# A change to a kernel

A Trainium2 kernel in Tile. Each change is traced through the code before it is run; then its result is given, and at the end why.

## The inputs

From the reference program:

~~~python
kernel_name = 'mk_decoder_preln_d1_seqx_r4_c810b8'
~~~

The reference program's inputs, by name, type and shape:

~~~text
x: float32 [4, 512, 512]
ctx_512: float32 [4, 512, 128]
L0_attn_w_norm: float32 [512]
L0_attn_W_in: float32 [2576, 512]
L0_attn_w_conv: float32 [1024, 1, 4]
L0_attn_dt_bias: float32 [16]
L0_attn_A_log: float32 [16]
L0_attn_W_h2i: float32 [1024, 16]
L0_attn_W_out: float32 [512, 1024]
L0_ffn_gate_w: float32 [512, 16]
L0_ffn_expert_bias: float32 [16]
L0_ffn_shared_gate_w: float32 [512, 256]
L0_ffn_shared_up_w: float32 [512, 256]
L0_ffn_shared_down_w: float32 [256, 512]
L0_ffn_experts_gate_up: float32 [16, 512, 512]
L0_ffn_experts_down: float32 [16, 256, 512]
~~~

## The kernel

This version passes the check below.

~~~python
from collections import deque
from contextlib import ExitStack
import concourse.bass as bass
import concourse.tile as tile
from concourse import mybir
from concourse.bass import ts
from concourse.masks import make_identity
from concourse._compat import with_exitstack
F32 = mybir.dt.float32
I32 = mybir.dt.int32
AF = mybir.ActivationFunctionType
ALU = mybir.AluOpType
AX = mybir.AxisListType
PSUM = bass.MemoryType.PSUM
P = 128
B, L, D = 4, 512, 512
NT = B * L // P
TB = L // P
DC = D // P
DI = 1024
IC = DI // P
H, NS = 16, 16
SC = H * NS // P
KW = 4
OX, ODT, OB = DI, 2 * DI, 2 * DI + H
OC = OB + H * NS
TOTAL = OC + H * NS
KV, G, HD = 8, 4, 16
E, F = 16, 256
FC = F // P
NB = 2 * NT + E - 1
WR = DC * 2 * F + FC * D
EMPTY = 65536.0
ROWS = B * L + P
NW = 3
SL = 32
NQ = 3
LN_EPS = 1e-5
RMS_EPS = 1.1920929e-07
@with_exitstack
def decoder_layer(ctx: ExitStack, tc: tile.TileContext, a: dict, out: bass.AP):
    nc = tc.nc
    ctx.enter_context(tc.manual_schedule(engines={mybir.EngineType.PE}))
    cpool = ctx.enter_context(tc.tile_pool(name="const", bufs=1))
    stat = ctx.enter_context(tc.tile_pool(name="stat", bufs=2))
    ident = cpool.tile([P, P], F32, name="ident")
    make_identity(nc, ident)
    eps_ln = cpool.tile([P, 1], F32, name="eps_ln")
    nc.vector.memset(eps_ln, LN_EPS)
    eps_rms = cpool.tile([P, 1], F32, name="eps_rms")
    nc.vector.memset(eps_rms, RMS_EPS)
    one = cpool.tile([P, 1], F32, name="one")
    nc.vector.memset(one, 1.0)
    res = cpool.tile([P, NT, D], F32, name="res")
    x_t = a["x"].rearrange("b (j p) d -> p (b j) d", p=P)
    for j in range(TB):
        nc.sync.dma_start(out=res[:, j, :], in_=x_t[:, j, :])
    h_d = tc.dram_tile([ROWS, D], F32, name="h_d")
    def power(dst, src, eps):
        nc.scalar.activation(dst, src, AF.Sqrt, bias=eps)
        nc.vector.reciprocal(dst, dst)
    def norm_parts(b, tag):
        mv = stat.tile([P, TB, 2], F32, tag=f"mv{tag}", name=f"mv{tag}{b}")
        rstd = stat.tile([P, TB], F32, tag=f"rstd{tag}", name=f"rstd{tag}{b}")
        def part(j):
            st = stat.tile([P, 6], F32, tag="bn", bufs=3, name=f"bn{tag}{b}_{j}")
            nc.vector.bn_stats(out=st, in_=res[:, b * TB + j, :])
            nc.vector.bn_aggr(out=mv[:, j, :], in_=st)
        return (mv, rstd), part, lambda: power(rstd, mv[:, :, 1], eps_ln)
    def norm_stats(b, tag):
        stats, part, last = norm_parts(b, tag)
        for j in range(TB):
            part(j)
        last()
        return stats
    def normed(eng, dst, src, mv, rstd, j):
        eng.tensor_scalar(
            dst, src, mv[:, j, 0:1], rstd[:, j : j + 1], ALU.subtract, ALU.mult
        )
    psums = ExitStack()
    psums.enter_context(
        tc.manual_schedule(engines={mybir.EngineType.DVE, mybir.EngineType.Activation})
    )
    p_mm = psums.enter_context(tc.tile_pool(name="p_mm", bufs=3, space=PSUM))
    p_sc = psums.enter_context(tc.tile_pool(name="p_sc", bufs=2, space=PSUM))
    p_av = psums.enter_context(tc.tile_pool(name="p_av", bufs=1, space=PSUM))
    def bank(name, shape=(P, L)):
        return p_mm.tile(list(shape), F32, tag="mm", name=name)
    MM, TR = 0.86, 0.6
    DVE_US = 1.7
    ENG = mybir.EngineType
    class Lagged:
        def __init__(self):
            self.now = 0
            self.todo = {ENG.DVE: deque(), ENG.Activation: deque()}
        def add(self, *items):
            left = list(items)
            def push():
                if left:
                    eng, us, fn = left[0]
                    self.todo[eng].append((self.now + 1, us, fn, push, left))
            push()
            return lambda: not left
        def run(self, eng, budget):
            q = self.todo[eng]
            while q and q[0][0] <= self.now and budget > 0:
                _, us, fn, push, left = q.popleft()
                fn()
                left.pop(0)
                push()
                budget -= us
        def step(self, dve=DVE_US, act=9.0):
            self.now += 1
            self.run(ENG.Activation, act)
            self.run(ENG.DVE, dve)
    lag = Lagged()
    def until(*tests):
        while not all(t() for t in tests):
            yield None
    ssm_pools = ExitStack()
    wp = ssm_pools.enter_context(tc.tile_pool(name="ssm_w", bufs=1, side="right"))
    sp = ssm_pools.enter_context(tc.tile_pool(name="ssm_s", bufs=1, side="right"))
    wn = wp.tile([P, DC], F32, name="wn")
    nc.scalar.dma_start(out=wn, in_=a["w_norm"])
    dtb = wp.tile([P, SC], F32, name="dtb")
    nega = wp.tile([P, SC], F32, name="nega")
    wcv = wp.tile([P, IC, KW], F32, name="wcv")
    W_D, W_X, W_Z, W_B, W_C = 0, SC, SC + IC, SC + 2 * IC, 2 * SC + 2 * IC
    win = wp.tile([P, 3 * SC + 2 * IC, DC, P], F32, name="win")
    wout = wp.tile([P, IC, D], F32, name="wout")
    wh2i = wp.tile([P, IC // G, P], F32, name="wh2i")
    def load_win(eng, lo, n):
        eng.dma_start(out=win[:, lo : lo + n], in_=a["w_in"][:, lo : lo + n])
    load_win(nc.scalar, W_D, 1)
    load_win(nc.scalar, W_D + 1, 1)
    nc.scalar.dma_start(out=dtb, in_=a["dt_bias"])
    nc.scalar.dma_start(out=nega, in_=a["A_log"])
    nc.scalar.dma_start(out=wcv, in_=a["w_conv"])
    for lo, n in (
        (W_X, 1), (W_X + 1, 1), (W_X + 2, 2), (W_Z, 2), (W_B, 1), (W_C, 1), (W_X + 4, 4),
        (W_Z + 2, 2), (W_B + 1, 1), (W_C + 1, 1), (W_Z + 4, 4),
    ):
        load_win(nc.sync, lo, n)
    nc.sync.dma_start(out=wh2i, in_=a["w_h2i"])
    nc.sync.dma_start(out=wout, in_=a["w_out"].rearrange("(c p) d -> p c d", p=P))
    for b in range(1, B):
        nc.sync.dma_start(out=res[:, ts(b, TB), :], in_=x_t[:, ts(b, TB), :])
    hw = DI // H
    hmean = wp.tile([P, SL], F32, name="hmean")
    nc.gpsimd.memset(hmean, 0.0)
    for i in range(P // hw):
        nc.gpsimd.memset(hmean[i * hw : (i + 1) * hw, ts(i, NS)], 0.5 / hw)
    hsel = wp.tile([P, SC, H], F32, name="hsel")
    nc.gpsimd.memset(hsel, 0.5)
    for s in range(SC):
        base = s * P
        nc.gpsimd.affine_select(
            out=hsel[:, s], in_=hsel[:, s], compare_op=ALU.is_ge, fill=0.0,
            base=base, pattern=[[-NS, H]], channel_multiplier=1,
        )
        nc.gpsimd.affine_select(
            out=hsel[:, s], in_=hsel[:, s], compare_op=ALU.is_ge, fill=0.0,
            base=NS - 1 - base, pattern=[[NS, H]], channel_multiplier=-1,
        )
    hsum = wp.tile([P, SC, G, SL], F32, name="hsum")
    nc.gpsimd.memset(hsum, 0.0)
    for g in range(G):
        nc.gpsimd.tensor_copy(hsum[:, :, g, 0:H], hsel)
    ssm_of = {}
    def ssm_stats(bs):
        n = len(bs)
        mv, r, rn, t = (
            wp.tile([P, n, TB] + k, F32, name=f"{name}{bs[0]}")
            for name, k in (("smv", [2]), ("sr", []), ("srn", []), ("st", []))
        )
        for i, b in enumerate(bs):
            for j in range(TB):
                st = stat.tile([P, 6], F32, tag="bn", bufs=3, name=f"bns{b}_{j}")
                nc.vector.bn_stats(out=st, in_=res[:, b * TB + j, :])
                nc.vector.bn_aggr(out=mv[:, i, j, :], in_=st)
        power(r, mv[:, :, :, 1], eps_ln)
        nc.vector.tensor_mul(t, r, r)
        nc.vector.tensor_mul(t, t, mv[:, :, :, 1])
        power(rn, t, eps_rms)
        nc.vector.tensor_mul(rn, rn, r)
        nc.vector.tensor_mul(t, r, mv[:, :, :, 0])
        nc.vector.tensor_scalar_add(r, r, 1.0)
        for i, b in enumerate(bs):
            ssm_of[b] = mv[:, i], rn[:, i], r[:, i], t[:, i]
    xns = {}
    def ssm_normed(b, j):
        if b >= B or j >= TB:
            return
        mv, ms, r1, mr = ssm_of[b]
        r = res[:, b * TB + j, :]
        xn = sp.tile([P, D], F32, tag="xn", bufs=2, name=f"xn{b}_{j}")
        normed(nc.vector if b == 0 else nc.gpsimd, xn, r, mv, ms, j)
        nc.gpsimd.tensor_scalar(
            r, r, r1[:, j : j + 1], mr[:, j : j + 1], ALU.mult, ALU.subtract
        )
        xns[b, j] = xn
    def ssm(b):
        xnT = sp.tile([P, DC, L], F32, tag="xnT", name=f"xnT{b}")
        for j in range(TB):
            xn = xns.pop((b, j))
            pt = bank(f"ptx{b}_{j}", (P, DC, P))
            for c in range(DC):
                nc.tensor.transpose(pt[:, c, :], xn[:, ts(c, P)], ident)
            nc.vector.tensor_tensor(
                xnT[:, :, ts(j, P)], pt,
                wn.unsqueeze(2).to_broadcast([P, DC, P]), ALU.mult,
            )
            ssm_normed(b, j + 2)
            yield TR
        def project(piece, name):
            pm = bank(name)
            for c in range(DC):
                nc.tensor.matmul(
                    pm, lhsT=win[:, piece, c, :], rhs=xnT[:, c, :],
                    start=(c == 0), stop=(c == DC - 1),
                )
                if c == 1:
                    yield 2 * MM
            return pm
        dts, das, lts = [], [], []
        for s in range(SC):
            pd = yield from project(W_D + s, f"pd{b}_{s}")
            lt = sp.tile([P, L], F32, tag="xs", bufs=4, name=f"lt{b}_{s}")
            nc.scalar.activation(lt, pd, AF.Abs, bias=dtb[:, s : s + 1])
            nc.scalar.activation(lt, lt, AF.Exp, scale=-1.0)
            dt = sp.tile([P, L], F32, tag=f"dt{s}", name=f"dt{b}_{s}")
            nc.vector.tensor_scalar(dt, pd, dtb[:, s : s + 1], 0.0, ALU.add, ALU.max)
            dts.append(dt)
            lts.append(lt)
            das.append(sp.tile([P, L], F32, tag=f"da{s}", name=f"da{b}_{s}"))
            yield 2 * MM
        def log():
            for lt in lts:
                nc.scalar.activation(lt, lt, AF.Ln, bias=one)
        def plus():
            for dt, lt in zip(dts, lts):
                nc.vector.tensor_add(dt, dt, lt)
        def decay():
            for s in range(SC):
                nc.scalar.activation(das[s], dts[s], AF.Exp, scale=nega[:, s : s + 1])
        stepped = lag.add(
            (ENG.Activation, 4.0, log), (ENG.DVE, 1.4, plus), (ENG.Activation, 1.4, decay)
        )
        zg = sp.tile([P, IC, L], F32, tag="zg", name=f"zg{b}")
        gated = []
        def gate(i):
            pz = yield from project(W_Z + i, f"pz{b}_{i}")
            z = zg[:, i, :]
            nc.scalar.activation(z, pz, AF.Tanh, scale=0.5)
            gated.append(lag.add((
                ENG.DVE, 0.75,
                lambda: nc.vector.scalar_tensor_tensor(z, z, 1.0, pz, ALU.add, ALU.mult),
            )))
            yield 2 * MM
        def convolve(i, xss):
            px = yield from project(W_X + i, f"px{b}_{i}")
            xc = sp.tile([P, L], F32, tag="xc", bufs=3, name=f"xc{b}_{i}")
            nc.scalar.activation(xc, px, AF.Copy, scale=wcv[:, i, KW - 1 : KW])
            def taps():
                for d in range(1, KW):
                    nc.vector.scalar_tensor_tensor(
                        xc[:, d:], px[:, : L - d], wcv[:, i, KW - 1 - d : KW - d],
                        xc[:, d:], ALU.mult, ALU.add,
                    )
            def tanh():
                xs = sp.tile([P, L], F32, tag="xs", bufs=4, name=f"xs{b}_{i}")
                nc.scalar.activation(xs, xc, AF.Tanh, scale=0.5)
                xss.append(xs)
            def silu():
                xs = xss[i % G]
                nc.vector.scalar_tensor_tensor(xs, xs, 1.0, xc, ALU.add, ALU.mult)
            done = lag.add(
                (ENG.DVE, 2.25, taps), (ENG.Activation, 0.65, tanh), (ENG.DVE, 0.7, silu)
            )
            yield 2 * MM
            return done
        hcs = []
        for s in range(SC):
            xss, done = [], []
            for i in range(s * G, (s + 1) * G):
                done.append((yield from convolve(i, xss)))
                if i == 0:
                    yield from until(stepped)
                if len(done) > 2:
                    yield from until(done[-3])
            if b == 0 and s == 1:
                ssm_stats(range(1, B))
            yield from gate(2 * s)
            yield from gate(2 * s + 1)
            yield from until(*done)
            pm = bank(f"pxm{b}_{s}")
            for g in range(G):
                nc.tensor.matmul(
                    pm[ts(g, SL), :], lhsT=hmean, rhs=xss[g], start=True, stop=True
                )
            u = dts[s]
            nc.vector.tensor_mul(u, pm, u)
            yield MM
            pb = yield from project(W_B + s, f"pb{b}_{s}")
            nc.vector.tensor_mul(u, pb, u)
            yield 2 * MM
            hc = sp.tile([P, L], F32, tag=f"hc{s}", name=f"hc{b}_{s}")
            nc.vector.tensor_tensor_scan(hc, das[s], u, 0.0, ALU.mult, ALU.add)
            pc = yield from project(W_C + s, f"pc{b}_{s}")
            nc.vector.tensor_mul(hc, pc, hc)
            hcs.append(hc)
            yield 2 * MM
        for i in range(2 * SC, IC):
            yield from gate(i)
        py = bank(f"py{b}")
        for s in range(SC):
            nc.tensor.matmul(
                py, lhsT=hsum[:, s].rearrange("p g n -> p (g n)"), rhs=hcs[s],
                start=(s == 0), stop=(s == SC - 1),
            )
        y = sp.tile([P, L], F32, tag="y", name=f"y{b}")
        nc.scalar.copy(y, py)
        yield 2 * MM
        yield from until(*gated)
        for i in range(0, IC, 2):
            pis = [bank(f"pi{b}_{i + n}") for n in range(2)]
            for n in range(2):
                g = (i + n) % G
                nc.tensor.matmul(
                    pis[n], lhsT=wh2i[g * SL : g * SL + H, i // G, :],
                    rhs=y[g * SL : g * SL + H, :], start=True, stop=True,
                )
            for n in range(2):
                nc.vector.tensor_mul(zg[:, i + n, :], pis[n], zg[:, i + n, :])
            yield MM
        for j in range(2):
            ssm_normed(b + 1, j)
        for j in range(TB):
            po = bank(f"po{b}_{j}", (P, D))
            for i in range(IC):
                nc.tensor.matmul(
                    po, lhsT=zg[:, i, ts(j, P)], rhs=wout[:, i, :],
                    start=(i == 0), stop=(i == IC - 1),
                )
                if i % 2 == 1 and i < IC - 1:
                    yield 2 * MM
            r = res[:, b * TB + j, :]
            nc.vector.tensor_add(r, po, r)
            yield 2 * MM
    SSM_US = TB * TR + (3 * SC + 2 * IC + 2 * TB) * DC * MM + (SC + 2 + IC // 2) * MM
    att_pools = ExitStack()
    ap = att_pools.enter_context(tc.tile_pool(name="att_1", bufs=1))
    s2 = att_pools.enter_context(tc.tile_pool(name="att_2", bufs=2))
    qps, kts, vas = [], [], []
    for n in range(NQ):
        qp = ap.tile([P, TB, G, SL], F32, name=f"qp{n}")
        nc.gpsimd.memset(qp, 0.0)
        qps.append(qp)
        kt = ap.tile([P, L], F32, name=f"kt{n}")
        nc.gpsimd.memset(kt, 1.0)
        kts.append(kt)
    for n in range(2):
        va = ap.tile([P, TB, KV, SL], F32, name=f"va{n}")
        nc.gpsimd.memset(va, 0.0)
        nc.gpsimd.memset(va[:, :, :, HD : HD + 1], 1.0)
        vas.append(va)
    units = [(b, v) for b in range(B) for v in range(KV)]
    NU = len(units)
    STEPS = 2 * TB
    q_stats = {}
    def load_values(b):
        cs = ap.tile([P, TB, KV * HD], F32, tag="cs", name=f"cs{b}")
        nc.sync.dma_start(out=cs, in_=a["ctx"][b].rearrange("(j p) e -> p j e", p=P))
        for j in range(TB):
            nc.gpsimd.tensor_copy(
                vas[b % 2][:, j, :, 0:HD], cs[:, j, :].rearrange("p (v d) -> p v d", d=HD)
            )
    def load_keys(i):
        b, v = units[i]
        for g in range(G):
            nc.sync.dma_start(
                out=kts[i % NQ][g * SL : g * SL + HD, :], in_=a["ctx_t"][b, ts(v, HD), :]
            )
    def norm_queries(i):
        b, v = units[i]
        mv, rstd = q_stats[b]
        for j in range(TB):
            normed(
                nc.gpsimd, qps[i % NQ][:, j, :, 0:HD],
                res[:, b * TB + j, ts(v, G * HD)].rearrange("p (g d) -> p g d", d=HD),
                mv, rstd, j,
            )
    def queries(i, tag):
        pt = bank(f"pt{tag}{i}")
        for j in range(TB):
            nc.tensor.transpose(
                pt[:, ts(j, P)], qps[i % NQ][:, j].rearrange("p g s -> p (g s)"), ident
            )
        qT = s2.tile([P, L], F32, tag=f"qT{tag}", name=f"qT{tag}{i}")
        nc.scalar.copy(qT, pt)
        return qT
    def maxima(i, qT, step):
        j, g0 = step // 2, 2 * (step % 2)
        ps = p_sc.tile([P, 2, L], F32, tag="sc", name=f"pm{i}_{step}")
        for g in (g0, g0 + 1):
            nc.tensor.matmul(
                ps[:, g - g0, :],
                lhsT=qT[g * SL : g * SL + HD, ts(j, P)],
                rhs=kts[i % NQ][g * SL : g * SL + HD, :],
                start=True, stop=True,
            )
        nc.vector.tensor_reduce(
            qps[i % NQ][:, j, g0 : g0 + 2, HD], ps, AX.X, ALU.max, negate=True
        )
    def weights(i, qT, ex, step):
        c, g0 = step // 2, 2 * (1 - step % 2)
        ps = p_sc.tile([P, 2, L], F32, tag="sc", name=f"pw{i}_{step}")
        for g in (g0, g0 + 1):
            rows = slice(g * SL, g * SL + HD + 1)
            nc.tensor.matmul(
                ps[:, g - g0, :], lhsT=kts[i % NQ][rows, ts(c, P)], rhs=qT[rows, :],
                start=True, stop=True,
            )
        nc.scalar.activation(ex[:, g0 : g0 + 2, :], ps, AF.Exp, scale=1.0 / HD**0.5)
    def values(i, pav, ex, c):
        b, v = units[i]
        for g in range(G):
            nc.tensor.matmul(
                pav[ts(g, SL), :], lhsT=vas[b % 2][:, c, v, :], rhs=ex[:, g, :],
                start=(c == 0), stop=(c == TB - 1),
            )
    def finish(i, av):
        b, v = units[i]
        pt = bank(f"ptv{i}", (P, TB * G, SL))
        for j in range(TB):
            nc.tensor.transpose(
                pt[:, ts(j, G), :].rearrange("p g s -> p (g s)"), av[:, ts(j, P)], ident
            )
        rs = s2.tile([P, TB * G], F32, tag="rs", name=f"rs{i}")
        nc.vector.reciprocal(rs, pt[:, :, HD])
        o = s2.tile([P, TB * G, HD], F32, tag="o", name=f"o{i}")
        nc.vector.tensor_tensor(
            o, pt[:, :, 0:HD], rs.unsqueeze(2).to_broadcast([P, TB * G, HD]), ALU.mult
        )
        r = res[:, ts(b, TB), ts(v, G * HD)]
        nc.gpsimd.tensor_add(r, r, o.rearrange("p (j g) d -> p j (g d)", g=G))
    ffn = {}
    def open_ffn():
        ssm_pools.close()
        hp_ = ctx.enter_context(tc.tile_pool(name="ffn_h", bufs=1, side="right"))
        ffn["hp"] = hp_
        ffn["hT"] = hp_.tile([P, DC, NT * P], F32, name="hT")
        ffn["lgt"] = hp_.tile([P, NT, E], F32, name="lgt")
        gw = ffn["gw"] = hp_.tile([P, DC, E], F32, name="gw")
        nc.sync.dma_start(out=gw, in_=a["gate_w"].rearrange("(c p) e -> p c e", p=P))
        ebias = ffn["ebias"] = hp_.tile([P, E], F32, name="ebias")
        nc.sync.dma_start(out=ebias, in_=a["expert_bias"].partition_broadcast(P))
        gu = ffn["gu"] = hp_.tile([P, DC, 2 * F], F32, name="gus")
        nc.sync.dma_start(
            out=gu[:, :, 0:F], in_=a["shared_gate_w"].rearrange("(c p) f -> p c f", p=P)
        )
        nc.sync.dma_start(
            out=gu[:, :, F:], in_=a["shared_up_w"].rearrange("(c p) f -> p c f", p=P)
        )
        zero = hp_.tile([P, D], F32, tag="hn", bufs=2, name="zero")
        nc.gpsimd.memset(zero, 0.0)
        for rows in (h_d, out):
            nc.sync.dma_start(out=rows[ts(NT, P), :], in_=zero)
        dn = ffn["dn"] = hp_.tile([P, FC, D], F32, name="dns")
        nc.sync.dma_start(out=dn, in_=a["shared_down_w"].rearrange("(c p) d -> p c d", p=P))
    hns = {}
    def ffn_normed(b, j, eng):
        if j >= TB:
            return
        tt = b * TB + j
        hn = ffn["hp"].tile([P, D], F32, tag="hn", bufs=2, name=f"hn{tt}")
        normed(eng, hn, res[:, tt, :], *ffn["stats"], j)
        hns[tt] = hn
    def ffn_start(b):
        ffn["stats"], part, last = norm_parts(b, "f")
        return lag.add(
            *[(ENG.DVE, 0.9, lambda j=j: part(j)) for j in range(TB)], (ENG.DVE, 0.2, last)
        )
    def ffn_first(b, eng):
        for j in range(2):
            ffn_normed(b, j, eng)
    def ffn_input(b, bank, eng, bank_l=None):
        hp_, hT, lgt, gw = ffn["hp"], ffn["hT"], ffn["lgt"], ffn["gw"]
        pl = bank_l(f"pl{b}", (P, TB, E)) if bank_l else None
        def logits(j):
            nonlocal pl
            if pl is None:
                pl = bank(f"pl{b}", (P, TB, E))
            for c in range(DC):
                nc.tensor.matmul(
                    pl[:, j, :], lhsT=hT[:, c, ts(b * TB + j, P)], rhs=gw[:, c, :],
                    start=(c == 0), stop=(c == DC - 1),
                )
        for j in range(TB):
            tt = b * TB + j
            hn = hns.pop(tt)
            nc.sync.dma_start(out=h_d[ts(tt, P), :], in_=hn)
            pt = bank(f"pth{tt}", (P, DC, P))
            for c in range(DC):
                nc.tensor.transpose(pt[:, c, :], hn[:, ts(c, P)], ident)
            nc.scalar.copy(hT[:, :, ts(tt, P)], pt)
            ffn_normed(b, j + 2, eng)
            yield TR
            if bank_l and j > 0:
                logits(j - 1)
                yield 1.6
        for j in range(TB - 1 if bank_l else 0, TB):
            logits(j)
            yield 1.6
        nc.vector.tensor_copy(lgt[:, ts(b, TB), :], pl)
    def shared(t, bank):
        hp_, hT, gu, dn = ffn["hp"], ffn["hT"], ffn["gu"], ffn["dn"]
        act = hp_.tile([P, FC, L], F32, tag="act", bufs=2, name=f"act{t}")
        for f in range(FC):
            pg, pu = bank(f"pg{t}_{f}"), bank(f"pu{t}_{f}")
            for pp, lo in ((pg, f * P), (pu, F + f * P)):
                for c in range(DC):
                    nc.tensor.matmul(
                        pp, lhsT=gu[:, c, lo : lo + P], rhs=hT[:, c, ts(t, L)],
                        start=(c == 0), stop=(c == DC - 1),
                    )
                    if c == 1:
                        yield 2 * MM
                if pp is pg:
                    sg = hp_.tile([P, L], F32, tag="sg", bufs=2, name=f"sg{t}_{f}")
                    nc.scalar.activation(sg, pg, AF.Tanh, scale=0.5)
                    done = lag.add((
                        ENG.DVE, 0.75,
                        lambda sg=sg, pg=pg: nc.vector.scalar_tensor_tensor(
                            sg, sg, 1.0, pg, ALU.add, ALU.mult
                        ),
                    ))
                else:
                    yield from until(done)
                    nc.vector.tensor_mul(act[:, f, :], pu, sg)
                yield 2 * MM
        for j in range(TB):
            tt = t * TB + j
            po = bank(f"pe{tt}", (P, D))
            for f in range(FC):
                nc.tensor.matmul(
                    po, lhsT=act[:, f, ts(j, P)], rhs=dn[:, f, :],
                    start=(f == 0), stop=(f == FC - 1),
                )
            r = res[:, tt, :]
            nc.vector.scalar_tensor_tensor(r, po, 0.5, r, ALU.mult, ALU.add)
            nc.sync.dma_start(out=out[ts(tt, P), :], in_=r)
            yield 2 * MM
    SHARED_US = 6 * TB * MM
    FFN_US = TB * (TR + 1.6)
    def beside_last():
        ffn_first(0, nc.vector)
        for b in range(B - 1):
            yield from ffn_input(b, bank, nc.gpsimd)
            more = shared(b, bank)
            if b + 1 < B - 1:
                yield from until(lambda: finished >= KV * (b + 2))
                started = ffn_start(b + 1)
                while not started():
                    yield next(more)
                ffn_first(b + 1, nc.gpsimd)
            yield from more
    ssm_stats([0])
    for j in range(2):
        ssm_normed(0, j)
    nc.scalar.activation(nega, nega, AF.Exp)
    nc.vector.tensor_scalar_mul(nega, nega, -1.0)
    for _ in ssm(0):
        lag.step(dve=99.0)
    load_values(0)
    load_values(1)
    load_keys(0)
    load_keys(1)
    q_stats[0] = norm_stats(0, "q")
    norm_queries(0)
    qT_of = {0: queries(0, "q")}
    norm_queries(1)
    qm = None
    qm_next = av = None
    exs = {}
    beside = [(lambda b=b: ssm(b), STEPS * (b * KV - 1) + 1, SSM_US) for b in range(1, B)]
    beside.append((beside_last, STEPS * (NU + 1), (B - 1) * (SHARED_US + FFN_US)))
    work, quota, owed = None, 0.0, 0.0
    finished = 0
    def fill(step):
        nonlocal work, quota, owed
        if work is None:
            if not beside:
                return
            make, until, us = beside.pop(0)
            if not beside:
                open_ffn()
            work = make()
            quota, owed = us / (until - step), 0.0
            fill.until = until
        owed += quota
        last = step >= fill.until - 1
        while owed > 0 or last:
            try:
                us = next(work)
            except StopIteration:
                work = None
                return
            if us is not None:
                owed -= us
            elif last:
                lag.step(dve=99.0)
            else:
                return
    for i in range(-1, NU):
        pav = p_av.tile([P, L], F32, tag="av", name=f"pav{i}") if i >= 0 else None
        if i + 2 < NU and i >= 0:
            load_keys(i + 2)
            if units[i + 2][1] == 0 and units[i + 2][0] >= 2:
                load_values(units[i + 2][0])
        for s in range(STEPS):
            step = STEPS * (i + 1) + s
            if i + 1 < NU:
                maxima(i + 1, qT_of[i + 1], s)
            if i >= 0:
                if s % 2 == 0:
                    exs[s // 2] = s2.tile([P, G, L], F32, tag="ex", name=f"ex{i}_{s}")
                weights(i, qm, exs[s // 2], s)
                if s % 2 == 1 and s > 1:
                    values(i, pav, exs[s // 2 - 1], s // 2 - 1)
            if i >= 0 and i + 2 < NU:
                b, v = units[i + 2]
                if v == 0 and s == 1:
                    q_stats[b], part, last = norm_parts(b, "q")
                if v == 0 and 1 <= s <= TB:
                    part(s - 1)
                if v == 0 and s == TB:
                    last()
                if s == TB + 1:
                    norm_queries(i + 2)
            if (i, s) == (NU - KV - 3, 0):
                assert finished >= KV
                ffn_start(0)
            lag.step()
            if s == STEPS - 2 and i + 2 < NU:
                qT_of[i + 2] = queries(i + 2, "q")
            fill(step)
            if s == 0 and i >= 1:
                finish(i - 1, av)
                finished = i
        if i + 1 < NU:
            qm_next = queries(i + 1, "m")
        if i >= 0:
            values(i, pav, exs[TB - 1], TB - 1)
            av = s2.tile([P, L], F32, tag="av", bufs=1, name=f"av{i}")
            nc.scalar.copy(av, pav)
        qm = qm_next
    finish(NU - 1, av)
    while work is not None:
        fill(STEPS * (NU + 1))
    started = ffn_start(B - 1)
    while not started():
        lag.step(dve=99.0)
    ffn_first(B - 1, nc.vector)
    att_pools.close()
    psums.close()
    hT, lgt, ebias = ffn["hT"], ffn["lgt"], ffn["ebias"]
    with ExitStack() as ph:
        rp = ph.enter_context(tc.tile_pool(name="route", bufs=1))
        fs = ph.enter_context(tc.tile_pool(name="ffn_s", bufs=2))
        p_tr = ph.enter_context(tc.tile_pool(name="p_trm", bufs=2, space=PSUM))
        p_g = ph.enter_context(tc.tile_pool(name="p_g", bufs=2, space=PSUM))
        p_u = ph.enter_context(tc.tile_pool(name="p_u", bufs=2, space=PSUM))
        p_o = ph.enter_context(tc.tile_pool(name="p_o", bufs=2, space=PSUM))
        def bank_o(name, shape=(P, L)):
            return p_o.tile(list(shape), F32, tag="o", name=name)
        def iota(name, shape, pattern, base=0, cm=0):
            t = rp.tile(shape, F32, name=name)
            nc.gpsimd.iota(
                t, pattern=pattern, base=base, channel_multiplier=cm,
                allow_small_or_imprecise_dtypes=True,
            )
            return t
        order = iota("order", [P, E], [[-1, E]], base=E)
        row128 = iota("row128", [P, P], [[1, P]])
        rowblk = iota("rowblk", [P, NB], [[1, NB]])
        part = iota("part", [P, 1], [[0, 1]], cm=1)
        thr = iota("thr", [P, NT], [[P, NT]])
        ids = iota("ids", [P, 2, NT], [[0, 2], [P, NT]], base=1, cm=1)
        spare = iota("spare", [P, 1], [[0, 1]], base=NT * P + 1, cm=1)
        ones = rp.tile([P, P], F32, name="ones")
        nc.gpsimd.memset(ones, 1.0)
        before = rp.tile([P, P], F32, name="before")
        nc.gpsimd.affine_select(
            out=before, in_=ones, compare_op=ALU.is_ge, fill=0.0,
            base=-1, pattern=[[1, P]], channel_multiplier=-1,
        )
        resume = rp.tile([P, E, NT], F32, name="resume")
        nc.gpsimd.memset(resume, 1.0)
        nc.gpsimd.memset(resume[:, :, 0:1], 0.0)
        wts = []
        for n in range(NW):
            wts.append(rp.tile([P, WR], F32, name=f"wt{n}"))
        def wide(t, shape):
            return t.unsqueeze(2).to_broadcast(shape)
        def choices():
            shape = [P, NT, E]
            order_b = order.unsqueeze(1).to_broadcast(shape)
            score, key, rank = (
                rp.tile(shape, F32, name=n) for n in ("score", "key", "rank")
            )
            nc.scalar.activation(score, lgt, AF.Sigmoid)
            nc.vector.tensor_tensor(
                key, score, ebias.unsqueeze(1).to_broadcast(shape), ALU.add
            )
            best = rp.tile([P, NT], F32, name="best")
            picks = rp.tile([P, 2, NT, E], F32, name="picks")
            for n in range(2):
                pick = picks[:, n]
                nc.vector.tensor_reduce(best, key, AX.X, ALU.max)
                nc.vector.tensor_tensor(pick, key, wide(best, shape), ALU.is_equal)
                nc.vector.tensor_tensor(rank, pick, order_b, ALU.mult)
                nc.vector.tensor_reduce(best, rank, AX.X, ALU.max)
                nc.vector.tensor_tensor(pick, rank, wide(best, shape), ALU.is_equal)
                if n == 0:
                    nc.vector.scalar_tensor_tensor(key, pick, -1e30, key, ALU.mult, ALU.add)
            wgt = rp.tile([P, 2, NT], F32, name="wgt")
            for n in range(2):
                nc.vector.tensor_mul(rank, picks[:, n], score)
                nc.vector.tensor_reduce(wgt[:, n], rank, AX.X, ALU.add)
            total = rp.tile([P, NT], F32, name="total")
            nc.vector.tensor_add(total, wgt[:, 0], wgt[:, 1])
            nc.vector.tensor_scalar_add(total, total, 1e-20)
            nc.vector.reciprocal(total, total)
            nc.vector.tensor_tensor(
                wgt, wgt, total.unsqueeze(1).to_broadcast([P, 2, NT]), ALU.mult
            )
            return picks, wgt
        def slots(picks):
            sel = rp.tile([P, NT, E], F32, name="sel")
            nc.vector.tensor_add(sel, picks[:, 0], picks[:, 1])
            sel_f = sel.rearrange("p t e -> p (t e)")
            pc = p_g.tile([P, E, NT], F32, tag="g", name="pcnt")
            nc.tensor.matmul(
                pc.rearrange("p e t -> p (e t)"), lhsT=ones,
                rhs=sel.rearrange("p t e -> p e t"), start=True, stop=True,
            )
            pb = p_u.tile([P, NT, E], F32, tag="u", name="pbef")
            nc.tensor.matmul(
                pb.rearrange("p t e -> p (t e)"), lhsT=before, rhs=sel_f, start=True, stop=True
            )
            upto = rp.tile([P, E, NT], F32, name="upto")
            nc.vector.tensor_tensor_scan(
                upto.rearrange("p e t -> p (e t)"),
                resume.rearrange("p e t -> p (e t)"),
                pc.rearrange("p e t -> p (e t)"), 0.0, ALU.mult, ALU.add,
            )
            over = rp.tile([P, E, NT], F32, name="over")
            nc.vector.tensor_tensor(
                over, upto[:, :, NT - 1 : NT].to_broadcast([P, E, NT]),
                thr.unsqueeze(1).to_broadcast([P, E, NT]), ALU.is_gt,
            )
            nblk = rp.tile([P, E], F32, name="nblk")
            nc.vector.tensor_reduce(nblk, over, AX.X, ALU.add)
            ends = rp.tile([P, E], F32, name="ends")
            nc.vector.tensor_tensor_scan(ends, ones[:, 0:E], nblk, 0.0, ALU.mult, ALU.add)
            base = rp.tile([P, E], F32, name="base")
            nc.vector.tensor_sub(base, ends, nblk)
            nc.vector.tensor_scalar_mul(base, base, float(P))
            nc.vector.tensor_sub(upto, upto, pc)
            nc.vector.tensor_tensor(upto, upto, wide(base, [P, E, NT]), ALU.add)
            nc.vector.tensor_tensor(sel, pb, upto.rearrange("p e t -> p t e"), ALU.add)
            pos = rp.tile([P, 2 * NT], F32, name="pos")
            for n in range(2):
                nc.vector.tensor_mul(picks[:, n], picks[:, n], sel)
            nc.vector.tensor_reduce(
                pos, picks.rearrange("p n t e -> p (n t) e"), AX.X, ALU.add
            )
            done = rp.tile([P, NB, E], F32, name="done")
            nc.vector.tensor_tensor(
                done, wide(rowblk, [P, NB, E]),
                ends.unsqueeze(1).to_broadcast([P, NB, E]), ALU.is_ge,
            )
            eblk = rp.tile([P, NB], F32, name="eblk")
            nc.vector.tensor_reduce(eblk, done, AX.X, ALU.add)
            return pos, eblk
        def tables(pos, wgt, eblk):
            pos_i = rp.tile([P, 2 * NT], I32, name="pos_i")
            nc.vector.tensor_copy(pos_i, pos)
            at_i = rp.tile([P, 2, 2 * NT], I32, name="at_i")
            nc.vector.tensor_single_scalar(at_i[:, 0], pos_i, P - 1, op=ALU.bitwise_and)
            nc.vector.tensor_single_scalar(at_i[:, 1], pos_i, 7, op=ALU.arith_shift_right)
            at = rp.tile([P, 2, 2 * NT], F32, name="at")
            nc.vector.tensor_copy(at, at_i)
            pt = p_tr.tile([P, 2, NB], F32, tag="tr", name="ptab")
            G8 = NT // 2
            flat = [P, G8, NB]
            for n in range(4):
                s = ts(n, G8)
                hot = fs.tile([P, G8, P], F32, tag="hot", name=f"hot{n}")
                nc.vector.tensor_tensor(
                    hot, row128.unsqueeze(1).to_broadcast([P, G8, P]),
                    wide(at[:, 0, s], [P, G8, P]), ALU.is_equal,
                )
                val = fs.tile([P, G8, 2, NB], F32, tag="val", name=f"val{n}")
                blk = fs.tile(flat, F32, tag="blk", name=f"blk{n}")
                nc.vector.tensor_tensor(
                    blk, rowblk.unsqueeze(1).to_broadcast(flat), wide(at[:, 1, s], flat),
                    ALU.is_equal,
                )
                for m, x in enumerate((ids, wgt)):
                    x = x.rearrange("p n t -> p (n t)")[:, s]
                    nc.vector.tensor_tensor(val[:, :, m, :], blk, wide(x, flat), ALU.mult)
                for t in range(G8):
                    nc.tensor.matmul(
                        pt.rearrange("p a k -> p (a k)"), lhsT=hot[:, t, :],
                        rhs=val[:, t].rearrange("p a k -> p (a k)"),
                        start=(n == 0 and t == 0), stop=(n == 3 and t == G8 - 1),
                    )
            wslot = rp.tile([P, NB], F32, name="wslot")
            nc.scalar.copy(wslot, pt[:, 1, :])
            none = rp.tile([P, NB], F32, name="none")
            nc.vector.tensor_single_scalar(none, pt[:, 0, :], 0.5, op=ALU.is_lt)
            nc.vector.scalar_tensor_tensor(none, none, spare, pt[:, 0, :], ALU.mult, ALU.add)
            row_i = rp.tile([P, NB], I32, name="row_i")
            nc.vector.tensor_scalar_add(row_i, none, -1.0)
            return row_i, wslot
        def weight_rows(eblk):
            same = rp.tile([P, NB], F32, name="same")
            nc.vector.memset(same[:, 0:NW], 0.0)
            nc.vector.tensor_tensor(same[:, NW:], eblk[:, NW:], eblk[:, : NB - NW], ALU.is_equal)
            row = rp.tile([P, NB], F32, name="wrow")
            nc.vector.tensor_scalar(row, eblk, float(P), part, ALU.mult, ALU.add)
            nc.vector.scalar_tensor_tensor(row, same, EMPTY, row, ALU.mult, ALU.add)
            row_i = rp.tile([P, NB], I32, name="wrow_i")
            nc.vector.tensor_copy(row_i, row)
            return row_i
        def gather(k):
            nc.gpsimd.indirect_dma_start(
                out=wts[k % NW], out_offset=None, in_=a["experts"],
                in_offset=bass.IndirectOffsetOnAxis(ap=w_i[:, k : k + 1], axis=0),
                bounds_check=E * P - 1, oob_is_err=False,
            )
            xg = fs.tile([P, D], F32, tag="xg", bufs=3, name=f"xg{k}")
            nc.gpsimd.indirect_dma_start(
                out=xg, out_offset=None, in_=h_d,
                in_offset=bass.IndirectOffsetOnAxis(ap=row_i[:, k : k + 1], axis=0),
                bounds_check=ROWS - 1, oob_is_err=True,
            )
            return xg
        def turn_in(k, xg):
            pt = p_tr.tile([P, DC, P], F32, tag="tr", name=f"ptg{k}")
            for c in range(DC):
                nc.tensor.transpose(pt[:, c, :], xg[:, ts(c, P)], ident)
            xT = fs.tile([P, DC, P], F32, tag="xT", name=f"xT{k}")
            nc.vector.tensor_copy(xT, pt)
            return xT
        def up(k, xT):
            pg = p_g.tile([P, 2 * F], F32, tag="g", name=f"pgb{k}")
            for c in range(DC):
                nc.tensor.matmul(
                    pg, lhsT=xT[:, c, :], rhs=wts[k % NW][:, ts(c, 2 * F)],
                    start=(c == 0), stop=(c == DC - 1),
                )
            sg = fs.tile([P, F], F32, tag="sgb", name=f"sgb{k}")
            nc.scalar.activation(sg, pg[:, 0:F], AF.Silu)
            act = fs.tile([P, F], F32, tag="actb", name=f"actb{k}")
            nc.vector.tensor_mul(act, pg[:, F:], sg)
            return act
        def turn_act(k, act):
            pt = p_u.tile([P, FC, P], F32, tag="u", name=f"pta{k}")
            for f in range(FC):
                nc.tensor.transpose(pt[:, f, :], act[:, ts(f, P)], ident)
            aT = fs.tile([P, FC, P], F32, tag="aT", name=f"aT{k}")
            nc.scalar.copy(aT, pt)
            return aT
        def down(k, aT):
            po = p_o.tile([P, D], F32, tag="o", name=f"pob{k}")
            for f in range(FC):
                lo = DC * 2 * F + f * D
                nc.tensor.matmul(
                    po, lhsT=aT[:, f, :], rhs=wts[k % NW][:, lo : lo + D],
                    start=(f == 0), stop=(f == FC - 1),
                )
            y = fs.tile([P, D], F32, tag="y", bufs=3, name=f"y{k}")
            nc.vector.tensor_scalar_mul(y, po, wslot[:, k : k + 1])
            nc.gpsimd.indirect_dma_start(
                out=out,
                out_offset=bass.IndirectOffsetOnAxis(ap=row_i[:, k : k + 1], axis=0),
                in_=y, in_offset=None, bounds_check=ROWS - 1, compute_op=ALU.add,
            )
        def bank_g(name, shape):
            return p_g.tile(list(shape), F32, tag="g", name=name)
        for _ in ffn_input(B - 1, bank_o, nc.vector, bank_g):
            pass
        rest = shared(B - 1, bank_o)
        def some(n):
            for _ in range(n):
                next(rest, None)
                lag.step(dve=99.0)
        picks, wgt = choices()
        some(5)
        pos, eblk = slots(picks)
        w_i = weight_rows(eblk)
        some(4)
        row_i, wslot = tables(pos, wgt, eblk)
        xgs = {k: gather(k) for k in range(2)}
        some(99)
        xT = turn_in(0, xgs.pop(0))
        aT = None
        for k in range(NB):
            act = up(k, xT)
            if k + 1 < NB:
                xT = turn_in(k + 1, xgs.pop(k + 1))
            if k > 0:
                down(k - 1, aT)
            if k + 2 < NB:
                xgs[k + 2] = gather(k + 2)
            aT = turn_act(k, act)
        down(NB - 1, aT)
def kernel(**inputs):
    import numpy as np
    import concourse.bacc as bacc
    from concourse.bass_utils import run_bass_kernel_spmd
    def get(name):
        return np.asarray(inputs[name])
    def by_state(v):
        return np.repeat(v, NS).reshape(SC, P).T
    def rows(w, chunks):
        return w.reshape(E, chunks, P, -1).transpose(0, 2, 1, 3).reshape(E * P, -1)
    def pieces(w):
        z, x, dt, b, c = np.split(w, [OX, ODT, OB, OC])
        w = np.concatenate([np.repeat(dt, NS, axis=0), x, z, b, c])
        return w.reshape(-1, P, DC, P).transpose(3, 0, 2, 1)
    h2i = np.zeros((G, SL, IC // G, P), np.float32)
    h2i[:, :H] = get("L0_attn_W_h2i").reshape(IC // G, G, P, H).transpose(1, 3, 0, 2)
    h2i = h2i.reshape(P, IC // G, P)
    arrays = {
        "x": get("x"),
        "ctx": get("ctx_512"),
        "ctx_t": get("ctx_512").transpose(0, 2, 1),
        "w_norm": get("L0_attn_w_norm").reshape(DC, P).T,
        "w_in": pieces(get("L0_attn_W_in")),
        "w_conv": get("L0_attn_w_conv").reshape(IC, P, KW).transpose(1, 0, 2),
        "dt_bias": by_state(get("L0_attn_dt_bias")),
        "A_log": by_state(get("L0_attn_A_log")),
        "w_h2i": h2i,
        "w_out": get("L0_attn_W_out").T,
        "gate_w": get("L0_ffn_gate_w"),
        "expert_bias": get("L0_ffn_expert_bias"),
        "shared_gate_w": get("L0_ffn_shared_gate_w"),
        "shared_up_w": get("L0_ffn_shared_up_w"),
        "shared_down_w": get("L0_ffn_shared_down_w"),
        "experts": np.concatenate(
            [
                rows(get("L0_ffn_experts_gate_up"), DC),
                rows(get("L0_ffn_experts_down"), FC),
            ],
            axis=1,
        ),
    }
    nc = bacc.Bacc("TRN2", target_bir_lowering=False, num_devices=1)
    sent, aps = {}, {}
    for name, v in arrays.items():
        v = np.ascontiguousarray(v)
        sent[f"in_{name}"] = v
        aps[name] = nc.dram_tensor(
            f"in_{name}", v.shape, mybir.dt.from_np(v.dtype), kind="ExternalInput"
        ).ap()
    out = nc.dram_tensor("out_x", (ROWS, D), F32, kind="ExternalOutput").ap()
    with tile.TileContext(nc) as tc:
        decoder_layer(tc, aps, out)
    r = run_bass_kernel_spmd(nc, [sent], core_ids=[0])
    return r.results[0]["out_x"][: B * L].reshape(B, L, D)
~~~

## The check

Each version is built for the chip and then run in the instruction-level simulator with its race detector on. The run must end, and the outputs must be finite and agree with the reference within bounds. A version can fail by a data race, a semaphore race, a deadlock, NaN or inf, wrong values, a read of memory that it has not written, or a refusal by the build. The simulator fills memory that was never written with NaN and refuses most reads of bytes that still belong to an earlier tile. Tile gives a tile its slot at its first write; tiles of one tag take their slots in the order in which the code first writes them, while other ready work may be reordered; a deadlock over slots is found when the kernel is built.

## Change 1, to the kernel above

~~~diff
--- before.py
+++ after.py
@@ -30,9 +30,9 @@
 FC = F // P
 NB = 2 * NT + E - 1
 WR = DC * 2 * F + FC * D
-EMPTY = 65536.0
 ROWS = B * L + P
-NW = 3
+NW = 4
+AHEAD = 3
 SL = 32
 NQ = 3
 LN_EPS = 1e-5
@@ -698,9 +698,7 @@
         resume = rp.tile([P, E, NT], F32, name="resume")
         nc.gpsimd.memset(resume, 1.0)
         nc.gpsimd.memset(resume[:, :, 0:1], 0.0)
-        wts = []
-        for n in range(NW):
-            wts.append(rp.tile([P, WR], F32, name=f"wt{n}"))
+        wts = rp.tile([P, NW * WR], F32, name="wts")
         def wide(t, shape):
             return t.unsqueeze(2).to_broadcast(shape)
         def choices():
@@ -825,22 +823,63 @@
             row_i = rp.tile([P, NB], I32, name="row_i")
             nc.vector.tensor_scalar_add(row_i, none, -1.0)
             return row_i, wslot
-        def weight_rows(eblk):
-            same = rp.tile([P, NB], F32, name="same")
-            nc.vector.memset(same[:, 0:NW], 0.0)
-            nc.vector.tensor_tensor(same[:, NW:], eblk[:, NW:], eblk[:, : NB - NW], ALU.is_equal)
-            row = rp.tile([P, NB], F32, name="wrow")
-            nc.vector.tensor_scalar(row, eblk, float(P), part, ALU.mult, ALU.add)
-            nc.vector.scalar_tensor_tensor(row, same, EMPTY, row, ALU.mult, ALU.add)
+        def weight_loads(eblk):
+            first = rp.tile([P, NB], F32, name="first")
+            nc.vector.memset(first[:, 0:1], 1.0)
+            nc.vector.tensor_tensor(
+                first[:, 1:], eblk[:, 1:], eblk[:, : NB - 1], ALU.is_gt
+            )
+            nc.vector.scalar_tensor_tensor(
+                first, eblk, E - 0.5, first, ALU.is_lt, ALU.mult
+            )
+            first_i = rp.tile([P, NB], I32, name="first_i")
+            nc.vector.tensor_copy(first_i, first)
             row_i = rp.tile([P, NB], I32, name="wrow_i")
-            nc.vector.tensor_copy(row_i, row)
-            return row_i
+            nc.vector.tensor_scalar(row_i, eblk, E - 1.0, float(P), ALU.min, ALU.mult)
+            run = rp.tile([P, NB], F32, name="run")
+            nc.vector.tensor_tensor_scan(run, ones[:, 0:NB], first, 0.0, ALU.mult, ALU.add)
+            place = rp.tile([P, NB], I32, name="place")
+            nc.vector.tensor_copy(place, run)
+            nc.vector.tensor_single_scalar(place, place, NW - 1, op=ALU.bitwise_and)
+            nc.vector.tensor_copy(run, place)
+            nc.vector.tensor_scalar_mul(place, run, float(WR))
+            return first_i, row_i, place
+        loads, places = {}, {}
+        def load(k):
+            if k >= NB:
+                return
+            first_i, wrow_i, place = w_i
+            def value(t, top):
+                return nc.sync.value_load(t[0:1, k : k + 1], min_val=0, max_val=top)
+            cond = value(first_i, 1)
+            row = value(wrow_i, (E - 1) * P)
+            at = value(place, (NW - 1) * WR)
+            loads[k] = nc.sync.dma_start(
+                out=wts[:, bass.ds(at, WR)], in_=a["experts"][bass.ds(row, P), :], cond=cond
+            )
+            for n in range(k):
+                no_dep(loads[k], loads[n])
+        def no_dep(later, earlier):
+            tc.declare_no_dep(
+                later.ins, earlier.ins, reason="another place of the ring, or ordered by PE"
+            )
+        def weight(k, lo, n):
+            return wts[:, bass.ds(places[k] + lo, n)]
+        def locate(k):
+            if k < NB:
+                places[k] = nc.tensor.value_load(
+                    w_i[2][0:1, k : k + 1], min_val=0, max_val=(NW - 1) * WR
+                )
+        def weigh(k, mm):
+            for n in loads:
+                if n > k:
+                    no_dep(mm, loads[n])
+            tc.add_manual_dep(
+                mm.ins, loads[k].ins.name,
+                mybir.DependencyInfo(mybir.DependencyClass.Sync, mybir.DependencyReason.DATA),
+                reason="the block's weights",
+            )
         def gather(k):
-            nc.gpsimd.indirect_dma_start(
-                out=wts[k % NW], out_offset=None, in_=a["experts"],
-                in_offset=bass.IndirectOffsetOnAxis(ap=w_i[:, k : k + 1], axis=0),
-                bounds_check=E * P - 1, oob_is_err=False,
-            )
             xg = fs.tile([P, D], F32, tag="xg", bufs=3, name=f"xg{k}")
             nc.gpsimd.indirect_dma_start(
                 out=xg, out_offset=None, in_=h_d,
@@ -858,10 +897,10 @@
         def up(k, xT):
             pg = p_g.tile([P, 2 * F], F32, tag="g", name=f"pgb{k}")
             for c in range(DC):
-                nc.tensor.matmul(
-                    pg, lhsT=xT[:, c, :], rhs=wts[k % NW][:, ts(c, 2 * F)],
+                weigh(k, nc.tensor.matmul(
+                    pg, lhsT=xT[:, c, :], rhs=weight(k, c * 2 * F, 2 * F),
                     start=(c == 0), stop=(c == DC - 1),
-                )
+                ))
             sg = fs.tile([P, F], F32, tag="sgb", name=f"sgb{k}")
             nc.scalar.activation(sg, pg[:, 0:F], AF.Silu)
             act = fs.tile([P, F], F32, tag="actb", name=f"actb{k}")
@@ -878,10 +917,10 @@
             po = p_o.tile([P, D], F32, tag="o", name=f"pob{k}")
             for f in range(FC):
                 lo = DC * 2 * F + f * D
-                nc.tensor.matmul(
-                    po, lhsT=aT[:, f, :], rhs=wts[k % NW][:, lo : lo + D],
+                weigh(k, nc.tensor.matmul(
+                    po, lhsT=aT[:, f, :], rhs=weight(k, lo, D),
                     start=(f == 0), stop=(f == FC - 1),
-                )
+                ))
             y = fs.tile([P, D], F32, tag="y", bufs=3, name=f"y{k}")
             nc.vector.tensor_scalar_mul(y, po, wslot[:, k : k + 1])
             nc.gpsimd.indirect_dma_start(
@@ -901,11 +940,15 @@
         picks, wgt = choices()
         some(5)
         pos, eblk = slots(picks)
-        w_i = weight_rows(eblk)
+        w_i = weight_loads(eblk)
+        for k in range(AHEAD):
+            load(k)
         some(4)
         row_i, wslot = tables(pos, wgt, eblk)
         xgs = {k: gather(k) for k in range(2)}
         some(99)
+        for k in range(2):
+            locate(k)
         xT = turn_in(0, xgs.pop(0))
         aT = None
         for k in range(NB):
@@ -914,9 +957,11 @@
                 xT = turn_in(k + 1, xgs.pop(k + 1))
             if k > 0:
                 down(k - 1, aT)
+                load(k - 1 + AHEAD)
             if k + 2 < NB:
                 xgs[k + 2] = gather(k + 2)
             aT = turn_act(k, act)
+            locate(k + 2)
         down(NB - 1, aT)
 def kernel(**inputs):
     import numpy as np
~~~

### Trace

1. Hunks in order.
- Constants: `EMPTY` goes, `NW` becomes 4, `AHEAD = 3`.
- `wts`: three `[P, WR]` tiles become one `[P, NW * WR]` tile in `route`.
- `weight_rows` becomes `weight_loads`: SBUF tiles `first`, `first_i`, `wrow_i`, `run`, `place`. New helpers `load` (SP `value_load`, conditional DMA into `wts`), `no_dep`, `weight`, `locate` (PE `value_load`) and `weigh`.
- `gather` loses the indirect weight DMA; tag `xg` is untouched.
- `up` and `down` take `rhs` at a register offset of `wts`, wrapped in `weigh`.
- Set-up: `load(0..2)`, `locate(0..1)`.
- Loop: `load(k - 1 + AHEAD)` after `down(k - 1)`, `locate(k + 2)` last.

2. SBUF, in KiB per partition. `WR = 4*512 + 2*512 = 3072` floats = 12. `wts` goes from 36 to 48. Live in this phase:
- `const`: 32.6. `stat`: about 0.3.
- `ffn_h`: hT 32, lgt 1, gw 0.3, gu 8, hn 4, dn 4, act 8, sg 4, about 61.4.
- `route`: wts 48, done 47*16*4 B = 2.9, picks 2, seven 1 KiB tiles, small tiles about 5, about 65.
- `ffn_s`: hot 8, val 5.9, blk 2.9, xg 6, xT 4, sgb 2, actb 2, aT 2, y 6, about 39.

The total is about 198 against about 208 usable, per the Trainium skill, "SBUF — State Buffer". The margin is about 10 KiB. The PSUM pools are unchanged at 8 banks.

3. Values of `weight_loads`. Example: expert 0 has three blocks and later experts two, so `eblk` = 0,0,0,1,1,2,2,3,3,4 and so on, then 16 for unused tail blocks.
- `first` = 1,0,0,1,0,1,0,1,0,1; it is 0 on the tail through `is_lt 15.5`.
- `run` = 1,1,1,2,2,3,3,4,4,5.
- `place` = (`run` & 3)*3072 = 3072 three times, 6144 twice, 9216 twice, 0 twice, 3072.
- `wrow_i` = min(eblk,15)*128 ≤ 1920, so rows end at 2048 = `E*P`.
- 9216 + 3072 = 12288 = `NW*WR`, in bounds.

All five tiles are written whole before the first `value_load`. The operands are SBUF on VectorE, and the integers are small and exact.

4. Is the ring deep enough in program order? Trip k=1 traces `up(1)`, `down(0)`, `load(3)`. Trip k=20 traces `down(19)`, `load(22)`. Trip k=44 traces `load(46)`, and trips 45 and 46 return on `k >= NB` (47). When `load(k+2)` is traced, blocks k and k+1 still have readers to come. `run` grows by at most 1 per block, so runs of blocks k..k+2 span at most three places out of four. A load never lands on a place still needed. `locate(k+2)` at the end of trip k precedes `up(k+2)`, and `places[0..1]` precede the loop. The indices close.

5. Does a load overwrite a place under an earlier reader? The register offset hides the columns, so a load counts as a write over `wts`. `load` removes edges only towards earlier loads: `for n in range(k): no_dep(loads[k], loads[n])`. The write-after-read edges to matmuls traced earlier stay, so `load(k+2)` waits for `down(k-1)`. The earlier user of the same place is four runs back, at block k-2 or before, and its readers precede `down(k-1)`. This side is closed by the edges left in place.

6. Write after write between loads of one place, for example loads 0 and 9 above. The direct edge is removed. `up(0)` has a Sync edge on `loads[0]`, and `load(9)` waits on matmuls up to `down(6)`. The Trainium skill, "PSUM — Partial Sum Buffer", states that matmuls start and complete in program order, so the chain load 0, `up(0)`, `down(6)`, load 9 holds. A block that starts a run always waits on its own real load.

7. Read after write for a block that does not start a run. Block 1 reads place 3072, written by load 0. `weigh(1)` adds an edge to `loads[1]`, a DMA with `cond` 0. Is load 0 still ordered? `weigh` drops only `n > k`, and `up(0)` precedes `up(1)` on PE under `tc.manual_schedule` for PE, entered on `ctx` and still open. `up(0)` itself waited on load 0. By induction every block follows the first block of its run on PE. Tail blocks keep the last `run`, so they read the last expert's loaded place, with finite weights and `wslot` 0, and scatter to the spare rows. No unwritten place is read.

8. Concurrent load and matmul. In trip k, `up(k)` runs beside loads k+1 and k+2 with the edges declared away. If such a load is real, its place differs by 1 or 2 modulo 4 from block k's place, so the bytes are disjoint. If it is skipped, its `at` may equal the place being read, but nothing is written. A race report here needs a skipped DMA to be counted as a write, which the printed lines do not show.

9. Does a skipped DMA satisfy its waiters? Every matmul of block 1 waits on `loads[1]`. The Trainium skill, "DMA: Bandwidth & Descriptors", says a DMA's completion is the full increment of 16. On a conditional DMA the Trainium skill does not say, and the lowering of `cond=` is not printed. If the skipped branch posts no increment, PE hangs at `up(1)`; if it posts one, the semaphore counts are unchanged. The printed lines pass `cond` as an argument of `dma_start`, not as a hand-written branch, so they contain no unsatisfied wait of their own.

10. Cycle on SP? Loads 0..2 are traced before `some(4)`, with the shared expert's `out` stores traced around them on the same queue. They need only VectorE results from `eblk`, which needs the PE matmuls in `slots`, traced earlier. Those loads have no earlier reader of `wts`. Later loads wait on PE work traced earlier, and that work waits only on loads ≤ k. No cycle forms.

11. Waits removed with the indirect weight gather. Its ordering against readers of `wts[k % NW]` is replaced by steps 5 to 7. The `xg` gather and the accumulating scatter into `out` keep their own edges through `row_i`, `h_d`, `y` and `out`.

12. Registers. SP takes 3 values for each of 47 loads, and PE one per block with at most three live. The live ranges are short in traced order. The SP loads depend only on `w_i` and SP is not in a manual schedule, so they may be ordered early, which would leave up to 141 values live. The register count is not printed. This is a possible build refusal, as is the register-offset `rhs`, but neither follows from the printed lines.

13. Weighing. No fault is certain. The possible ones are a build refusal over SP registers or the dynamic operands (step 12), a hang on a skipped DMA (step 9), and a race report on `wts` (step 8). The riskiest new access is `rhs=weight(k, ...)` read beside an in-flight load. It is closed by `add_manual_dep(mm.ins, loads[k].ins.name, ...)` with PE order, and by `NW = 4` exceeding the three-run window. The forecast is a pass, with moderate confidence.

Verdict before the run: it passes the check (chance of passing: 55 in 100).

### Result

The version passed the check. It also gave the right result on a Trainium2 chip.

## Why change 1 passed

A near version failed with a data race:

~~~text
RaceCondition: Single-core race (core 0)
READ(wts_5922) without proper synchronization with prior op WRITE(wts_5922) that updates DMAHW1_49 to 400, but this READ only waited on DMAHW1_49 >= 384. The prior op is SDMA packets on HWDGE queue of SP (qSPDynamicHW) engines 0,1,2,3,4,5,6,7,8,9,10,11,12,13,14,15 (#187 on engine 0).
[cut]
~~~

From that version to this one:

~~~diff
--- before.py
+++ after.py
@@ -875,4 +875,9 @@
                 if n > k:
                     no_dep(mm, loads[n])
+            tc.add_manual_dep(
+                mm.ins, loads[k].ins.name,
+                mybir.DependencyInfo(mybir.DependencyClass.Sync, mybir.DependencyReason.DATA),
+                reason="the block's weights",
+            )
         def gather(k):
             xg = fs.tile([P, D], F32, tag="xg", bufs=3, name=f"xg{k}")
~~~

The riskiest access is `rhs=weight(k, ...)` in `up` and `down`. It reads `wts` at a register offset while SP fills other places of the ring. The rule is in the Trainium skill, "DMA: Bandwidth & Descriptors": a DMA's data has landed only once its full increment of 16 has arrived, and completion is not FIFO per issuing engine. Each reader must therefore wait, itself or through an earlier reader on PE, on the load that fills its place.

`tc.add_manual_dep(mm.ins, loads[k].ins.name, ...)` supplies that wait. `load` declares each load independent of all earlier ones, and `weigh` drops the edges to loads with `n > k`. At `up(k)` with k below 46, `loads[k + 1]` is already traced. The automatic edge likely follows only the newest writers, so nothing reaches `loads[k]`.

The near version lacks this edge. Its message shows a read of `wts_5922` that waited for `DMAHW1_49 >= 384`, while the SP write takes it to 400, one increment of 16 further. The pair is likely a matmul and its block's load; the message names no block. On a chip that read could see stale weights (not run).

A block with `cond` 0 follows its run's first block in PE order. The runs of blocks k to k+2 cover at most three of the `NW = 4` places.

The trace in hindsight. The forecast was right. Steps 7 and 13 decided it, naming the `add_manual_dep` edge on `loads[k]` with PE order; the near version's race confirms that edge. Step 8 is false in one detail: from k = 1 on, `load(k + 2)` is traced after `up(k)`, so no edge between them is declared away, and by step 5's reading of the edges that load waits for `up(k)`. The reader with edges to loads k+1 and k+2 declared away is `down(k)`, and the disjoint places hold for it as well.

Step 7's "`weigh` drops only `n > k`" can suggest that automatic edges to earlier loads would order the read, but the near version shows they were not enough. Step 5 guessed how the builder tracks a register-offset write. Steps 8, 9 and 12 rested on the unprinted lowering of `cond=` and the register count.

For these inputs the result settles three doubts: the build accepts the registers and the dynamic `rhs`, a skipped DMA releases its waiters on the chip too, and the detector reports no race on skipped loads.

To carry over. Where a change declares edges away between DMA loads into one ring tile and its readers at register offsets, check that every reader keeps an explicit Sync edge, or a PE-order chain, to the load that fills its place. Also check that the ring is at least as deep as the window of runs in flight.
